# Stacked graph convolutions over nodes and edges, with residuals and normalisation

A Trainium2 kernel in raw Bass, and a series of changes to it. Each change is traced through the code, then its result is given.

The kernel builds edge and window tables, splits each convolution's weights into a rounded part and a remainder, and runs `fused_pass` over groups of 512 nodes. Each step takes one pair of edge tiles and one group: PE turns rows through PSUM, ScalarE writes the rounded halves, VectorE writes the remainders, and PE multiplies them. Projected edge tiles go into the 32-slot `ring`, up to `LEAD` pairs ahead of the group that uses them; `compare` builds `onehot`, and `add_up` collects the sums. GpSimd gathers edge rows and adds residuals, while SyncE loads and stores rows. Two halves of most buffers alternate by parity `s`, and counted semaphores order all five engines.

## The inputs

The reference program's inputs, by name, type and shape:

~~~text
x: float32 [100000, 128]
src: int32 [50000]
dst: int32 [50000]
L0_gnn_W1l: float32 [128, 128]
L0_gnn_b1l: float32 [128]
L0_gnn_W1r: float32 [128, 128]
L0_gnn_W2l: float32 [128, 128]
L0_gnn_b2l: float32 [128]
L0_gnn_W2r: float32 [128, 128]
L1_gnn_W1l: float32 [128, 256]
L1_gnn_b1: float32 [256]
L1_gnn_W1r: float32 [128, 256]
L1_gnn_W2l: float32 [256, 256]
L1_gnn_b2: float32 [256]
L1_gnn_W2r: float32 [256, 256]
L1_gnn_W3l: float32 [256, 128]
L1_gnn_b3: float32 [128]
L1_gnn_W3r: float32 [256, 128]
~~~

## The kernel

This version passes the check below. Parts that the changes do not touch are left out, as marked.

~~~python
from contextlib import ExitStack
import concourse.bass as bass
from concourse import mybir
ALU = mybir.AluOpType
ACT = mybir.ActivationFunctionType
F32 = mybir.dt.float32
F32R = mybir.dt.float32r
I32 = mybir.dt.int32
P = 128
T = 4
GROUP = P * T
EPS = 1e-5
NOWHERE = 1 << 28
RING = 32
LEAD = 6
BEHIND, AHEAD = 12, 5
class Counter:
    def __init__(self, sem, step=1):
        self.sem, self.step, self.base = sem, step, 0
    def at(self, k):
        return k * self.step + self.base
    def passed(self, k):
        self.base += k * self.step
class Program:
# ... lines 25 to 32 left out
    def counter(self, name, step=1):
        if name not in self.names:
            self.names[name] = Counter(self.ctx.enter_context(self.nc.semaphore(name)), step)
        return self.names[name]
    def sb(self, ctx, name, shape, dt=F32):
        return ctx.enter_context(self.nc.sbuf_tensor(f"{name}_{self.stage}", shape, dt))
    def ps(self, ctx, name, shape=(P, 512), dt=F32):
        return ctx.enter_context(self.nc.psum_tensor(f"{name}_{self.stage}", list(shape), dt))
# ... lines 41 to 50 left out
        def _(pool):
            pool.memset(pr.ident[:, :], 0.0).then_inc(s_zero.sem, 1)
            pool.memset(pr.ones[:, :], 1.0).then_inc(s_ones.sem, 1)
            pool.wait_ge(s_zero.sem, 1)
            pool.affine_select(out=pr.ident[:, :], in_=pr.ident[:, :], compare_op=ALU.not_equal, fill=1.0,
                               base=0, pattern=[[-1, P]], channel_multiplier=1).then_inc(s_ident.sem, 1)
            pool.wait_ge(s_ident.sem, 1)
            pool.wait_ge(s_ones.sem, 1)
def edge_tables(pr, src, dst):
    nc, E = pr.nc, pr.E
    J = pr.etiles
    C = -(-E // P)
# ... lines 63 to 71 left out
    rec_dram = nc.dram_tensor("rec_scratch", [P * C], F32, kind="Internal").ap()
    assert 2 * pr.groups >= J + 1, "two edge tiles a group, and one to spare"
    src1, dst1 = src, dst
    RB = -(-2 * pr.groups // P)
    rec_view = rec_dram
    pr.dst_rows = pr.sb(pr.ctx, "dst_rows", [P, RB, P])
    with ExitStack() as c:
# ... lines 79 to 102 left out
        def _(pool):
            pool.iota(pos[:, :], pattern=[[1, C]], base=0, channel_multiplier=C,
                      allow_small_or_imprecise_dtypes=True).then_inc(s_pos.sem, 1)
        n_loads = []
        @block.sync
        def _(sp):
            sp.wait_ge(s_fill.sem, 5)
            def load(to, frm):
                sp.dma_start(to, frm).then_inc(s_load.sem, 16)
                n_loads.append(1)
            def scan_layout(tile, shift):
# ... lines 114 to 129 left out
            sp.wait_ge(s_v.sem, K_REC)
            sp.dma_start(rec_view.rearrange("(p n) -> p n", n=C), key[:, :]).then_inc(s_rec.sem, 16)
            sp.wait_ge(s_rec.sem, 16)
            for b in range(RB):
# ... lines 134 to 137 left out
        N_LOADS = len(n_loads)
        @block.vector
        def _(v):
            def step(ins, k):
                ins.then_inc(s_v.sem, 1)
                v.wait_ge(s_v.sem, k)
# ... lines 144 to 189 left out
        def _(pe):
            pe.wait_ge(s_v.sem, 6)
            pe.matmul(pc[0:1, 0:P], first[:, C - 1:C], pr.ident[:, :], start=True, stop=True).then_inc(s_pe.sem, 1)
            pe.matmul(pc[0:1, P:2 * P], last[:, 0:1], pr.ident[:, :], start=True, stop=True).then_inc(s_pe.sem, 1)
            pe.wait_ge(s_v.sem, 13)
            for n in range(2):
                pe.matmul(pc[:, 2 * P + n:2 * P + n + 1], rows[:, n * P:(n + 1) * P], pr.ones[:, 0:1],
                          start=True, stop=True).then_inc(s_pe.sem, 1)
            pe.wait_ge(s_v.sem, 24)
            pe.wait_ge(s_rec.sem, 16 * (1 + RB))
            for bank, tile in enumerate((r_srcf, r_dstf, r_rec, r_out)):
                for b in range(RB):
                    n = min(P, J2 - b * P)
                    mm = pe.transpose(pt[bank][:, b * P:b * P + n], tile[0:n, b, :], pr.ident[0:n, 0:n])
            mm.then_inc(s_pe.sem, 1)
K_REC = 19
def window_tables(pr):
    nc, J, G, S = pr.nc, pr.etiles, pr.groups, pr.slots
    WB = pr.block
    B = S // WB
    RB = -(-2 * G // P)
    J2 = 2 * G
    moved = G * GROUP - pr.N
    dst_dram = nc.dram_tensor("dst_scratch", [RB * P, P], F32, kind="Internal").ap()
    slot_dram = nc.dram_tensor("slot_scratch", [S, 2], I32, kind="Internal").ap()
# ... lines 215 to 220 left out
    with ExitStack() as c:
# ... lines 222 to 244 left out
        LAST = 16 + 4 * B
        PER = 4
        @block.gpsimd
        def _(pool):
            pool.iota(pr.iota[:, :], pattern=[[1, P]], base=0, channel_multiplier=0,
                      allow_small_or_imprecise_dtypes=True)
            pool.iota(tile[:, :], pattern=[[WB, B]], base=0, channel_multiplier=1,
                      allow_small_or_imprecise_dtypes=True).then_inc(s_i.sem, 1)
            pool.wait_ge(s_v.sem, LAST)
            pool.wait_ge(s_d.sem, 16)
            for n in range(2 * B):
                pool.indirect_dma_start(got[:, n, :], None, dst_dram,
                                        bass.IndirectOffsetOnAxis(ap=column[:, n:n + 1], axis=0),
                                        bounds_check=RB * P - 1, oob_is_err=False).then_inc(s_g.sem, 16)
        @block.sync
        def _(sp):
            sp.dma_start(dst_dram.rearrange("(b p) q -> p b q", p=P), pr.dst_rows[:, :, :]).then_inc(s_d.sem, 16)
            sp.wait_ge(s_m.sem, 2)
            sp.dma_start(slot_dram.rearrange("(b p) s -> p b s", p=WB), slot[:, :, :]).then_inc(s_s.sem, 16)
            sp.wait_ge(s_s.sem, 16)
            sp.dma_start(pr.t_slot[:, :], slot_dram.rearrange("(a i) s -> a (i s)", a=1)).then_inc(s_s.sem, 16)
            sp.wait_ge(s_s.sem, 32)
        @block.tensor
        def _(pe):
            for b in range(RB):
                n = min(P, J2 - b * P)
                mm = pe.matmul(p_first[0:WB, b * P:b * P + n], pr.dst_rows[0:n, b, 0:1].to_broadcast([n, WB]),
                               pr.ident[0:n, 0:n], start=True, stop=True)
            mm.then_inc(s_pe.sem, 1)
            pe.wait_ge(s_v.sem, LAST)
            pe.matmul(p_bad[0:1, 0:1], bad_sum[:, :], pr.one_col[0:WB, :], start=True, stop=True).then_inc(s_pe.sem, 1)
            pe.wait_ge(s_x.sem, 2 * B)
            for n in range(2 * B):
                mm = pe.transpose(p_win[n // PER][:, (n % PER) * WB:(n % PER + 1) * WB], got[:, n, :],
                                  pr.ident[0:WB, 0:WB])
            mm.then_inc(s_pe.sem, 1)
        @block.vector
        def _(v):
            steps = []
            def step(ins):
                steps.append(ins)
                ins.then_inc(s_v.sem, 1)
                v.wait_ge(s_v.sem, len(steps))
            v.memset(pr.one_col[:, :], 1.0)
            v.wait_ge(s_i.sem, 1)
# ... lines 290 to 292 left out
            step(v.tensor_scalar(end[:, :], base[:, :], float(P), None, ALU.add))
            v.wait_ge(s_pe.sem, 1)
            step(v.tensor_copy(firsts[:, :], p_first[0:WB, 0:J2]))
            for b in range(B):
# ... lines 297 to 317 left out
            for n in range(2 * B):
                v.tensor_scalar(got[:, n, :], got[:, n, :], base[:, n // 2:n // 2 + 1], None,
                                ALU.subtract).then_inc(s_x.sem, 1)
            v.wait_ge(s_pe.sem, 3)
            v.tensor_copy(pr.odd[:, :], p_bad[0:1, 0:1])
            for n in range(2 * B):
                v.tensor_copy(t_win[:, (n // 2) * WB:(n // 2 + 1) * WB, n % 2],
                              p_win[n // PER][:, (n % PER) * WB:(n % PER + 1) * WB])
def weights(pr, convs):
# ... lines 327 to 331 left out
        cv["l2"] = pr.sb(pr.ctx, f"{n}_l2", [P, kt, 2, fo], F32R)
        cv["r2"] = pr.sb(pr.ctx, f"{n}_r2", [P, kt, 2, fo], F32R)
        cv["r_hi"], cv["r_lo"] = cv["r2"][:, :, 0, :], cv["r2"][:, :, 1, :]
        cv["bias"] = pr.sb(pr.ctx, f"{n}_bias", [P, fo])
        cv["bias2"] = pr.sb(pr.ctx, f"{n}_bias2", [2, 4, P], F32R)
    with ExitStack() as c:
        raw = pr.sb(c, "w_raw", [P, 2, 512])
        brow = pr.sb(c, "b_row", [2, 256])
        b_hi = pr.sb(c, "b_hi", [2, P], F32R)
        b_lo = pr.sb(c, "b_lo", [2, P])
        zero = pr.sb(c, "b_zero", [2, 4, P])
        r32 = pr.sb(c, "w_r32", [P, 2, 512])
        pw = [pr.ps(c, f"pw{i}") for i in range(2)]
        pbias = pr.ps(c, "pbias")
        s_in, s_pe, s_out, s_mid = (pr.counter("w_loaded", 16), pr.counter("w_turned"), pr.counter("w_done"),
                                    pr.counter("w_mid"))
        block = c.enter_context(nc.Block())
        @block.sync
        def _(sp):
            for i, cv in enumerate(convs):
                if i:
                    sp.wait_ge(s_out.sem, 2 * i)
                kt, fo = cv["w"], cv["f_out"]
                for m, key in enumerate(("Wl", "Wr")):
                    to = raw[:, m, 0:kt * fo].rearrange("p (k n) -> p k n", k=kt)
                    if cv["turned"]:
                        sp.dma_start(raw[:, m, 0:P], cv[key]).then_inc(s_in.sem, 16)
                    else:
                        sp.dma_start(to, cv[key].rearrange("(k p) n -> p k n", p=P)).then_inc(s_in.sem, 16)
                for n in range(2):
                    sp.dma_start(brow[n:n + 1, 0:fo], cv["b"].rearrange("(a n) -> a n", a=1)).then_inc(s_in.sem, 16)
        @block.tensor
        def _(pe):
            for i, cv in enumerate(convs):
                pe.wait_ge(s_in.sem, 64 * (i + 1))
                if i:
                    pe.wait_ge(s_out.sem, 2 * i)
                if cv["turned"]:
                    for m in range(2):
                        pe.transpose(pw[m][:, 0:P], raw[:, m, 0:P], pr.ident[:, :])
                pe.matmul(pbias[:, 0:cv["f_out"]], pr.ones[:, :], brow[0:1, 0:cv["f_out"]], start=True,
                          stop=True).then_inc(s_pe.sem, 1)
        @block.vector
        def _(v):
            v.memset(zero[:, :, :], 0.0)
            v.memset(r32[:, :, :], 1.0).then_inc(s_mid.sem, 1)
            v.wait_ge(s_mid.sem, 1)
            v.tensor_copy(pr.ones_r[:, :], r32[0:2, 0, 0:P]).then_inc(s_mid.sem, 1)
            v.wait_ge(s_mid.sem, 2)
            for i, cv in enumerate(convs):
                n = cv["w"] * cv["f_out"]
                v.wait_ge(s_pe.sem, i + 1)
                v.wait_ge(s_in.sem, 64 * (i + 1))
                left, right = (pw[0][:, 0:n], pw[1][:, 0:n]) if cv["turned"] else (raw[:, 0, 0:n], raw[:, 1, 0:n])
                kt, fo = cv["w"], cv["f_out"]
                cut = lambda t: t.rearrange("p (k n) -> p k n", k=kt)
                v.tensor_copy(cv["l32"][:, :, :], cut(left))
                v.tensor_copy(cv["bias"][:, :], pbias[:, 0:fo])
                v.tensor_copy(r32[:, 0, 0:n], left)
                v.tensor_copy(r32[:, 1, 0:n], right)
                v.tensor_copy(cv["l2"][:, :, 0, :], cut(left))
                v.tensor_copy(cv["r2"][:, :, 0, :], cut(right))
                v.tensor_copy(b_hi[:, :], brow[:, 0:P])
                v.tensor_copy(cv["bias2"][:, :, :], zero[:, :, :]).then_inc(s_mid.sem, 1)
                v.wait_ge(s_mid.sem, 2 * i + 3)
                for m, w2 in enumerate((cv["l2"], cv["r2"])):
                    v.tensor_tensor(w2[:, :, 1, :], cut(r32[:, m, 0:n]), w2[:, :, 0, :].bitcast(F32), ALU.subtract)
                v.tensor_tensor(b_lo[:, :], brow[:, 0:P], b_hi[:, :].bitcast(F32), ALU.subtract).then_inc(s_mid.sem, 1)
                v.wait_ge(s_mid.sem, 2 * i + 4)
                v.tensor_scalar(b_lo[:, :], b_lo[:, :], pr.ident[0:2, 1:2], None, ALU.mult).then_inc(s_out.sem, 1)
                v.wait_ge(s_out.sem, 2 * i + 1)
                for n in (0, 2):
                    ins = v.scalar_tensor_tensor(out=cv["bias2"][:, n, :], in0=b_hi[:, :].bitcast(F32),
                                                 scalar=pr.ident[0:2, 0:1], in1=b_lo[:, :],
                                                 op0=ALU.mult, op1=ALU.add)
                ins.then_inc(s_out.sem, 1)
def node_base(pr, g):
    return pr.N - GROUP if isinstance(g, int) and g == pr.groups - 1 else g * GROUP
def wait(eng, counter, k):
    if not isinstance(k, int) or k > 0:
        eng.wait_ge(counter.sem, counter.at(k))
def pairs(eng, first, end, body):
    turns = (end - first) // 3
    if turns > 0:
        with eng.Fori(0, turns) as turn:
            for n in range(3):
                body(turn * 3 + (first + n))
    for i in range(first + 3 * turns, end):
        body(i)
def fused_pass(pr, cv):
    nc, G = pr.nc, pr.groups
    kt, fo = cv["w"], cv["f_out"]
    narrow = fo == P
    U, per = 2, 2
    h, out, res = cv["h"], cv["out"], cv.get("res")
    norm = res is not None
    ZERO_OP = ALU.max if cv["relu"] else ALU.add
    FUNC = ACT.Relu if cv["relu"] else ACT.Copy
    with ExitStack() as c:
        rows_in = pr.sb(c, "f_rows_in", [P, 2, T, kt * P])
        t_hi = pr.sb(c, "f_t_hi", [P, 2, kt, GROUP], F32R)
        t_lo = pr.sb(c, "f_t_lo", [P, 2, kt, GROUP], F32R)
        onehot = pr.sb(c, "f_onehot", [P, 2, 2 * T, P], F32R)
        rows_out = pr.sb(c, "f_rows_out", [P, 2, T, fo])
        part = pr.sb(c, "f_part", [P, 2, T, P]) if narrow else None
        e_idx = pr.sb(c, "f_e_idx", [P, 2, 2], I32)
        e_rows = pr.sb(c, "f_e_rows", [P, 2, 2, kt * P])
        e_hi = pr.sb(c, "f_e_hi", [P, 2, kt, 2 * P], F32R)
        e_lo = pr.sb(c, "f_e_lo", [P, 2, kt, 2 * P], F32R)
# ... lines 441 to 456 left out
        rows_here = [pr.counter(f"f_rows_here{i}", 16) for i in range(2)]
        res_here = [pr.counter(f"f_res_here{i}", 16) for i in range(2)]
        stored = [pr.counter(f"f_stored{i}", 16) for i in range(2)]
        gathered = [pr.counter(f"f_gathered{i}", 32) for i in range(2)]
        names = ("turned", "hi", "lo", "onehot", "product", "copied", "part", "sum", "stats", "meanvar", "std",
                 "rstd", "shift", "normed", "index", "held", "eturned", "ehi", "elo", "eproduct", "ringhi",
                 "ringlo", "eps")
        (s_turned, s_hi, s_lo, s_onehot, s_product, s_copied, s_part, s_sum, s_stats, s_meanvar, s_std, s_rstd,
         s_shift, s_normed, s_index, s_held, s_eturned, s_ehi, s_elo, s_eproduct, s_ringhi, s_ringlo,
         s_eps) = [pr.counter("f_" + x) for x in names]
        s_done, per_group, late = (s_normed, 1, 2) if norm else (s_sum, U, 1)
        block = c.enter_context(nc.Block())
        def steps(eng, step):
            L = LEAD // 2
            for p in range(LEAD):
                step(None, p, p % 2, None, p // 2)
            for g in (0, 1):
                step(g, g + LEAD, g, 0, L)
            def pair(i):
                for s in range(2):
                    step(i * 2 + s, i * 2 + (s + LEAD), s, i, i + L)
            pairs(eng, 1, G // 2 - L - 1, pair)
            for g in (G - LEAD - 2, G - LEAD - 1):
                step(g, g + LEAD, g % 2, g // 2, g // 2 + L)
            for g in range(G - LEAD, G):
                step(g, None, g % 2, g // 2, None)
        def is_last(g):
            return isinstance(g, int) and g == G - 1
        def has(g, back):
            return g is not None and not (isinstance(g, int) and g < back)
        def turned_before(g, p):
            if p is None:
                return G - 1 if g == G - LEAD else None
            return None if isinstance(p, int) and p == 0 else p - 1
        def place(p, a):
            return ((p * 2 + a) % RING) * (2 * fo)
        def view(t, g, width):
            return t[bass.ds(node_base(pr, g), GROUP), 0:width].rearrange("(t p) f -> p t f", p=P)
        @block.sync
        def _(sp):
            def load_rows(g, s):
                wait(sp, s_turned, (g - 1) * kt)
                sp.dma_start(rows_in[:, s, :, :], view(h, g, kt * P)).then_inc(rows_here[s].sem, 16)
# ... lines 500 to 505 left out
                    wait(sp, stored[1 - s], G // 2)
                sp.dma_start(view(out, g, fo), rows_out[:, s, :, :]).then_inc(stored[s].sem, 16)
            for g in (0, 1):
                load_rows(g, g)
                if norm:
                    load_res(g, g)
            load_rows(2, 0)
            def step(g, s, more):
                if not (isinstance(g, int) and g >= G - 3):
                    load_rows(g + 3, 1 - s)
                if has(g, late):
                    store(g - late, (s - late) % 2)
                if more and norm:
                    load_res(g + 2, s)
            for g in (0, 1):
                step(g, g, True)
# ... lines 522 to 531 left out
        def _(pool):
            bound = pool.to_reg(pr.N - 1)
            def mark():
                return pool.tensor_tensor(held[:, :], pr.ones[:, 0:1], pr.ones[:, 0:1], ALU.mult)
# ... lines 536 to 539 left out
                                            bounds_check=bound, oob_is_err=False).then_inc(gathered[s].sem, 16)
            def refill(p, s):
                wait(pool, s_index, p + 1)
                wait(pool, s_held, p - 1)
                mark().then_inc(s_held.sem, 1)
                gather(s)
            def add_residual(g, s, i, u):
                here = slice(u * per, (u + 1) * per)
                if u == 0:
                    wait(pool, res_here[s], i + 1)
                wait(pool, s_copied, g * U + u + 1)
                pool.tensor_tensor(part[:, s, here, :], part[:, s, here, :], res_in[:, s, here, :],
                                   ALU.add).then_inc(s_part.sem, 1)
            def step(g, p, s, i, j):
                if norm and has(g, 1):
                    add_residual(g - 1, 1 - s, i - 1 + s, 1)
                if p is not None and not (isinstance(p, int) and p + 2 >= G):
                    refill(p + 2, s)
                if norm and g is not None:
                    add_residual(g, s, i, 0)
            mark().then_inc(s_held.sem, 1)
            for p in range(2):
                wait(pool, s_index, p + 1)
                gather(p)
            steps(pool, step)
            if norm:
                add_residual(G - 1, 1, G // 2 - 1, 1)
        @block.tensor
        def _(pe):
            def turn_edges(p, s, j):
                wait(pe, gathered[s], j + 1)
                wait(pe, s_elo, p)
                for k in range(kt):
                    for a in range(2):
                        at = (k * 2 + a) * P
                        mm = pe.transpose(e_turned[:, at:at + P], e_rows[:, s, a, k * P:(k + 1) * P], pr.ident[:, :])
                mm.then_inc(s_eturned.sem, 1)
            def turn_nodes(g, s, i):
                wait(pe, rows_here[s], i + 1)
                for k in range(kt):
                    wait(pe, s_lo, g * kt + k - 1)
                    bank = turned[(s * kt + k) % 2]
                    for t in range(T):
                        mm = pe.transpose(bank[:, t * P:(t + 1) * P], rows_in[:, s, t, k * P:(k + 1) * P],
                                          pr.ident[:, :])
                    mm.then_inc(s_turned.sem, 1)
            def places(g):
                _, at = nc.values_load_multi_w_load_instructions(
                    pr.t_slot[0:1, bass.ds(g * (2 * T), 2 * T)], engines=[mybir.EngineType.PE], min_val=0,
                    max_val=RING - 1, skip_runtime_bounds_check_because="they are numbers modulo RING")
                return at
            def multiply(g, s, at, banks):
                for u in banks:
                    wait(pe, s_onehot, g * U + u + 1)
                    if u == 0:
                        ready = g + LEAD - 2
                        wait(pe, s_lo, (g + 1) * kt)
                        wait(pe, s_ringlo, min(ready, G) if isinstance(g, int) else ready)
                    wait(pe, s_sum, g * U + u - 3)
                    bank = product[s * U + u]
                    if narrow:
                        pe.matmul(bank[:, :], pr.ones_r[:, :], cv["bias2"][:, :, :].rearrange("p a n -> p (a n)"),
# ... lines 602 to 622 left out
                    mm.then_inc(s_product.sem, 1)
            def project(p, s):
                wait(pe, s_elo, p + 1)
                wait(pe, s_ringlo, p)
                for a in range(2):
# ... lines 628 to 632 left out
                        mm = pe.matmul(to, e_lo[:, s, k, cols], cv["l2"][:, k, 0, :], start=False,
                                       stop=(k == kt - 1))
                mm.then_inc(s_eproduct.sem, 1)
            def step(g, p, s, i, j):
                if g is None and p == LEAD - 1:
                    turn_nodes(0, 0, 0)
                if g is not None:
                    at = places(g)
                    if not is_last(g):
                        turn_nodes(g + 1, 1 - s, i + s)
                    multiply(g, s, at, [0])
                q = turned_before(g, p)
                if q is not None:
                    project(q, 1 - s)
                if p is not None and not (isinstance(p, int) and p == G - 1):
                    turn_edges(p + 1, 1 - s, j + s)
                if g is not None:
                    multiply(g, s, at, [1])
            turn_edges(0, 0, 0)
            steps(pe, step)
        @block.scalar
        def _(act):
            def take_numbers(p, s):
                act.activation(e_idx[:, s, :], pr.t_src[:, bass.ds(p * 2, 2)], ACT.Copy).then_inc(s_index.sem, 1)
            def edges_hi(p, s):
                wait(act, s_eturned, p + 1)
                wait(act, s_eproduct, p - 1)
                act.activation(e_hi[:, s, :, :].rearrange("p k n -> p (k n)"), e_turned[:, 0:kt * 2 * P],
                               FUNC).then_inc(s_ehi.sem, 1)
            def nodes_hi(g, s):
                for k in range(kt):
                    wait(act, s_turned, g * kt + k + 1)
                    if k == 0:
                        wait(act, s_product, (g - 1) * U)
                    act.activation(t_hi[:, s, k, :], turned[(s * kt + k) % 2][:, :], FUNC).then_inc(s_hi.sem, 1)
            def copy_half(g, s, u):
                wait(act, s_product, g * U + u + 1)
                wait(act, s_sum, (g - 2) * U + u + 1)
                frm = product[s * U + u][:, :].rearrange("p (t a n) -> p t a n", t=per, a=2)[:, :, 0, :]
                act.activation(part[:, s, u * per:(u + 1) * per, :], frm, ACT.Copy).then_inc(s_copied.sem, 1)
            def ring_hi(p, s):
                wait(act, s_eproduct, p + 1)
                for a in range(2):
# ... lines 676 to 678 left out
            def deviation(g, s):
                wait(act, s_meanvar, g + 1)
                act.activation(std[:, s, :], mean_var[:, s, :, 1], ACT.Sqrt, bias=eps[:, :]).then_inc(s_std.sem, 1)
            def normalise(g, s, i):
                wait(act, s_shift, g + 1)
# ... lines 684 to 688 left out
            def step(g, p, s, i, j):
                if p is not None:
                    edges_hi(p, s)
                    if not (isinstance(p, int) and p + 2 >= G):
                        take_numbers(p + 2, s)
                if g is None and p == LEAD - 1:
                    nodes_hi(0, 0)
                if narrow and has(g, 1):
                    copy_half(g - 1, 1 - s, 1)
                if g is not None and not is_last(g):
                    nodes_hi(g + 1, 1 - s)
                if norm and has(g, 2):
                    normalise(g - 2, s, i - 1)
                if narrow and g is not None:
                    copy_half(g, s, 0)
                q = turned_before(g, p)
                if q is not None:
                    ring_hi(q, 1 - s)
                if norm and has(g, 1):
                    deviation(g - 1, 1 - s)
            if norm:
                wait(act, s_eps, 1)
            for p in range(2):
                take_numbers(p, p)
# ... lines 713 to 720 left out
        def _(v):
            def edges_lo(p, s):
                wait(v, s_ehi, p + 1)
                v.scalar_tensor_tensor(out=e_lo[:, s, :, :].rearrange("p k n -> p (k n)"),
                                       in0=e_turned[:, 0:kt * 2 * P], scalar=0.0,
                                       in1=e_hi[:, s, :, :].rearrange("p k n -> p (k n)").bitcast(F32),
                                       op0=ZERO_OP, op1=ALU.subtract).then_inc(s_elo.sem, 1)
            def nodes_lo(g, s):
                for k in range(kt):
                    wait(v, s_hi, g * kt + k + 1)
                    v.scalar_tensor_tensor(out=t_lo[:, s, k, :], in0=turned[(s * kt + k) % 2][:, :], scalar=0.0,
                                           in1=t_hi[:, s, k, :].bitcast(F32), op0=ZERO_OP,
                                           op1=ALU.subtract).then_inc(s_lo.sem, 1)
            def compare(g, s, u):
                n0, n = u * T, T
                wait(v, s_product, (g - 2) * U + u + 1)
                v.tensor_tensor(onehot[:, s, n0:n0 + n, :], pr.iota[:, :].unsqueeze(1).to_broadcast([P, n, P]),
                                pr.t_win2[:, bass.ds(g * (2 * T) + n0, n)].unsqueeze(2).to_broadcast([P, n, P]),
                                ALU.is_equal).then_inc(s_onehot.sem, 1)
            def add_up(g, s, i, u):
                n = g * U + u
                here = slice(u * per, (u + 1) * per)
                rows = total if norm else rows_out
                if u == 0 and norm:
                    wait(v, s_normed, g - 1)
                elif u == 0:
                    wait(v, stored[s], i)
                if narrow:
                    wait(v, s_part if norm else s_copied, n + 1)
                    halves = product[s * U + u][:, :].rearrange("p (t a n) -> p t a n", t=per, a=2)
                    v.tensor_tensor(rows[:, s, here, :], halves[:, :, 1, :], part[:, s, here, :],
                                    ALU.add).then_inc(s_sum.sem, 1)
                else:
                    wait(v, s_product, n + 1)
                    frm = product[s * U + u][:, :].rearrange("p (t f) -> p t f", f=fo)
                    v.tensor_tensor(rows[:, s, here, :], frm, cv["bias"][:, :].unsqueeze(1).to_broadcast([P, per, fo]),
                                    ALU.add).then_inc(s_sum.sem, 1)
            def moments(g, s):
                wait(v, s_sum, (g + 1) * U)
                for t in range(T):
                    ins = v.bn_stats(stats[:, s, t, :], total[:, s, t, :])
                ins.then_inc(s_stats.sem, 1)
            def aggregate(g, s):
                wait(v, s_stats, g + 1)
                v.memset(held_v[:, :], 0.0)
                for t in range(T):
                    ins = v.bn_aggr(mean_var[:, s, t, :], stats[:, s, t, :])
                ins.then_inc(s_meanvar.sem, 1)
            def inverse(g, s):
                wait(v, s_std, g + 1)
                v.reciprocal(rstd[:, s, :], std[:, s, :]).then_inc(s_rstd.sem, 1)
            def offset(g, s):
                wait(v, s_rstd, g + 1)
                v.scalar_tensor_tensor(out=shift[:, s, :], in0=mean_var[:, s, :, 0], scalar=-1.0,
                                       in1=rstd[:, s, :], op0=ALU.mult, op1=ALU.mult).then_inc(s_shift.sem, 1)
            def ring_lo(p, s):
                wait(v, s_ringhi, p + 1)
                for a in range(2):
                    ins = v.scalar_tensor_tensor(out=ring[:, bass.ds(place(p, a) + fo, fo)],
                                                 in0=e_product[:, a * fo:(a + 1) * fo],
                                                 scalar=pr.t_rec[:, bass.ds(p * 2 + a, 1)],
                                                 in1=ring[:, bass.ds(place(p, a), fo)].bitcast(F32),
                                                 op0=ALU.mult, op1=ALU.subtract)
                ins.then_inc(s_ringlo.sem, 1)
            def step(g, p, s, i, j):
                if norm and g is not None and not is_last(g):
                    compare(g + 1, 1 - s, 0)
                if norm and has(g, 2):
                    inverse(g - 2, s)
                if p is not None:
                    edges_lo(p, s)
                if norm and has(g, 2):
                    offset(g - 2, s)
                if g is None:
                    if p == LEAD - 1:
                        nodes_lo(0, 0)
                        compare(0, 0, 0)
                        compare(0, 0, 1)
                    if p > 0:
                        ring_lo(p - 1, 1 - s)
                    return
                if not is_last(g):
                    nodes_lo(g + 1, 1 - s)
                if has(g, 1):
                    add_up(g - 1, 1 - s, i - 1 + s, 1)
                if not norm and not is_last(g):
                    compare(g + 1, 1 - s, 0)
                if not is_last(g):
                    compare(g + 1, 1 - s, 1)
                if norm and has(g, 1):
                    moments(g - 1, 1 - s)
                if norm and has(g, 1):
                    aggregate(g - 1, 1 - s)
                if not norm:
                    add_up(g, s, i, 0)
                q = turned_before(g, p)
                if q is not None:
                    ring_lo(q, 1 - s)
                if norm:
                    add_up(g, s, i, 0)
            if norm:
                v.memset(eps[:, :], EPS).then_inc(s_eps.sem, 1)
            steps(v, step)
            if norm:
                inverse(G - 2, 0)
                offset(G - 2, 0)
            add_up(G - 1, 1, G // 2 - 1, 1)
            if norm:
                moments(G - 1, 1)
                aggregate(G - 1, 1)
                inverse(G - 1, 1)
                offset(G - 1, 1)
    for s in range(2):
        rows_here[s].passed(G // 2)
        stored[s].passed(G // 2)
        gathered[s].passed(G // 2)
        if norm:
            res_here[s].passed(G // 2)
# ... lines 839 to 841 left out
        q.passed(G * U)
    for q in (s_index, s_eturned, s_ehi, s_elo, s_eproduct, s_ringhi, s_ringlo):
        q.passed(G)
    s_held.passed(G - 1)
    if narrow:
        s_copied.passed(G * U)
    if norm:
        s_part.passed(G * U)
        s_eps.passed(1)
        for q in (s_stats, s_meanvar, s_std, s_rstd, s_shift, s_normed):
            q.passed(G)
def dense_pass(pr, cv):
    nc, G = pr.nc, pr.groups
    kt, fo = cv["w"], cv["f_out"]
    U = fo // P
    per = T // U
    h, out, res, relu = cv["h"], cv["out"], cv.get("res"), cv["relu"]
    with ExitStack() as c:
# ... lines 860 to 871 left out
        block = c.enter_context(nc.Block())
        def each(eng, body):
            body(0, 0, True)
            body(1, 1, True)
# ... lines 876 to 886 left out
        def _(sp):
            def load(g, s, first):
                if not first:
                    sp.wait_ge(s_t.sem, s_t.at((g - 1) * kt))
                sp.dma_start(rows_in[:, s, :, :], view(h, g, kt * P)).then_inc(s_in[s].sem, 16)
                if res is not None:
                    if not first:
                        sp.wait_ge(s_out.sem, s_out.at((g - 1) * U))
                    sp.dma_start(res_in[:, s, :, :], view(res, g, fo)).then_inc(s_res[s].sem, 16)
            def store(g, s):
                sp.wait_ge(s_out.sem, s_out.at((g + 1) * U))
                if isinstance(g, int) and g == G - 1:
                    sp.wait_ge(s_st[1 - s].sem, s_st[1 - s].at(G // 2))
                sp.dma_start(view(out, g, fo), rows_out[:, s, :, :]).then_inc(s_st[s].sem, 16)
# ... lines 901 to 916 left out
        def _(pe):
            def transposes(g, i, s):
                pe.wait_ge(s_in[s].sem, s_in[s].at(i + 1))
                for k in range(kt):
                    n = g * kt + k
# ... lines 922 to 928 left out
            def products(g, i, s):
                pe.wait_ge(s_lo.sem, s_lo.at((g + 1) * kt))
                for u in range(U):
                    n = g * U + u
                    bank = product[(s * U + u) % 4]
                    if not (isinstance(g, int) and g * U + u < 2 * U):
                        pe.wait_ge(s_out.sem, s_out.at(n - 2 * U + 1))
                    for tt in range(per):
                        t = u * per + tt
# ... lines 938 to 945 left out
            transposes(0, 0, 0)
            def both(g, i, s, more):
                if more:
                    transposes(g + 1, i + s, 1 - s)
# ... lines 950 to 958 left out
        def _(act):
            def body(g, s, first):
                for k in range(kt):
                    n = g * kt + k
                    act.wait_ge(s_t.sem, s_t.at(n + 1))
                    if not first and k == 0:
                        act.wait_ge(s_mm.sem, s_mm.at((g - 1) * U))
                    act.activation(t_hi[:, s, k, :], turned[(s * kt + k) % 2][:, :],
                                   ACT.Relu if relu else ACT.Copy).then_inc(s_hi.sem, 1)
            each(act, body)
        @block.vector
        def _(v):
            def halves(g, s):
                for k in range(kt):
                    n = g * kt + k
                    v.wait_ge(s_hi.sem, s_hi.at(n + 1))
                    v.scalar_tensor_tensor(out=t_lo[:, s, k, :], in0=turned[(s * kt + k) % 2][:, :],
                                           scalar=0.0, in1=t_hi[:, s, k, :].bitcast(F32),
                                           op0=ALU.max if relu else ALU.add,
                                           op1=ALU.subtract).then_inc(s_lo.sem, 1)
            def sums(g, i, s, first):
                for u in range(U):
                    n = g * U + u
# ... lines 982 to 1066 left out
        def _(v):
            def tile(j, first):
                col = bass.ds(j, 1)
                if not first:
                    v.wait_ge(s_add.sem, s_add.at(j))
                v.tensor_copy(i_src[:, :], pr.t_src[:, col])
                v.tensor_copy(rcol[:, :], pr.t_rec[:, col])
                v.tensor_copy(dcol[:, :], pr.t_dst[:, col])
                v.tensor_copy(i_out[:, :], pr.t_out[:, col]).then_inc(s_idx.sem, 1)
                v.wait_ge(s_idx.sem, s_idx.at(j + 1))
                v.wait_ge(s_got.sem, s_got.at(j + 1))
                v.tensor_scalar(scaled[:, :], rows[:, :], rcol[:, :], 0.0 if relu else None, ALU.mult,
                                ALU.max if relu else ALU.bypass).then_inc(s_v.sem, 1)
                v.wait_ge(s_pe.sem, s_pe.at(3 * j + 1))
                v.tensor_scalar(same[:, :], p_dst[:, 0:P], dcol[:, :], None, ALU.is_equal).then_inc(s_v.sem, 1)
                v.wait_ge(s_pe.sem, s_pe.at(3 * j + 2))
                v.tensor_copy(sums[:, :, :].rearrange("p k n -> p (k n)"), p_sum[:, 0:kt * P]).then_inc(s_v.sem, 1)
                v.wait_ge(s_pe.sem, s_pe.at(3 * j + 3))
                v.tensor_copy(proj[:, :], p_out[:, 0:fo]).then_inc(s_v.sem, 1)
            tile(0, True)
            with v.Fori(1, J) as j:
                tile(j, False)
        @block.tensor
        def _(pe):
            with pe.Fori(0, J) as j:
                pe.wait_ge(s_idx.sem, s_idx.at(j + 1))
                pe.matmul(p_dst[:, 0:P], dcol[:, :].to_broadcast([P, P]), pr.ident[:, :], start=True,
                          stop=True).then_inc(s_pe.sem, 1)
                pe.wait_ge(s_v.sem, s_v.at(4 * j + 2))
                for k in range(kt):
                    mm = pe.matmul(p_sum[:, k * P:(k + 1) * P], scaled[:, k * P:(k + 1) * P], same[:, :],
                                   start=True, stop=True)
                mm.then_inc(s_pe.sem, 1)
                pe.wait_ge(s_v.sem, s_v.at(4 * j + 3))
                for k in range(kt):
                    mm = pe.matmul(p_out[:, 0:fo], sums[:, k, :], cv["l32"][:, k, :], start=(k == 0),
                                   stop=(k == kt - 1))
                mm.then_inc(s_pe.sem, 1)
# ... lines 1105 to 1124 left out
        def view(t, g):
            return t[bass.ds(node_base(pr, g), GROUP), :].rearrange("(t p) f -> p t f", p=P)
# ... lines 1127 to 1135 left out
        def _(sp):
            def load(g, i, s):
                if not (isinstance(i, int) and i == 0):
                    sp.wait_ge(s_y.sem, s_y.at(g - 1))
                sp.dma_start(rows[:, s, :, :], view(frm, g)).then_inc(s_in[s].sem, 16)
            each(sp, load)
        @block.scalar
        def _(act):
            act.wait_ge(s_eps.sem, s_eps.at(1))
            def body(g, i, s):
                act.wait_ge(s_mv.sem, s_mv.at(g + 1))
                act.activation(std[:, s, :, 0], mv[:, s, :, 1], ACT.Sqrt, bias=eps[:, :]).then_inc(s_sd.sem, 1)
                act.wait_ge(s_y.sem, s_y.at(g + 1))
                if isinstance(g, int) and g == G - 1:
                    act.wait_ge(s_st[1 - s].sem, s_st[1 - s].at(G // 2))
                act.dma_start(view(to, g), done[:, s, :, :]).then_inc(s_st[s].sem, 16)
            each(act, body)
            for s in range(2):
                act.wait_ge(s_st[s].sem, s_st[s].at(G // 2))
        @block.vector
        def _(v):
            v.memset(eps[:, :], EPS).then_inc(s_eps.sem, 1)
            def body(g, i, s):
                v.wait_ge(s_in[s].sem, s_in[s].at(i + 1))
                for t in range(T):
                    ins = v.bn_stats(stats[:, s, t, :], rows[:, s, t, :])
                ins.then_inc(s_bn.sem, 1)
                v.wait_ge(s_bn.sem, s_bn.at(g + 1))
                v.memset(rstd[:, s, :, 0], 0.0)
                for t in range(T):
                    ins = v.bn_aggr(mv[:, s, t, :], stats[:, s, t, :])
                ins.then_inc(s_mv.sem, 1)
                v.wait_ge(s_sd.sem, s_sd.at(g + 1))
                v.reciprocal(rstd[:, s, :, 0], std[:, s, :, 0]).then_inc(s_rs.sem, 1)
                v.wait_ge(s_rs.sem, s_rs.at(g + 1))
                if not (isinstance(i, int) and i == 0):
                    v.wait_ge(s_st[s].sem, s_st[s].at(i))
                for t in range(T):
                    ins = v.tensor_scalar(done[:, s, t, :], rows[:, s, t, :], mv[:, s, t, 0:1], rstd[:, s, t, :],
                                          ALU.subtract, ALU.mult)
                ins.then_inc(s_y.sem, 1)
            each(v, body)
# ... lines 1178 to 1183 left out
def build(nc, x, src, dst, a_wl1, a_b1, a_wr1, a_wl2, a_b2, a_wr2, b_wl1, b_b1, b_wr1, b_wl2, b_b2, b_wr2,
          b_wl3, b_b3, b_wr3, out):
    N = x.shape[0]
    def scratch(name, width):
        return nc.dram_tensor(name, [N, width], F32, kind="Internal").ap()
# ... lines 1189 to 1220 left out
_INS = ["x", "src", "dst", "L0_gnn_W1l", "L0_gnn_b1l", "L0_gnn_W1r", "L0_gnn_W2l", "L0_gnn_b2l", "L0_gnn_W2r",
        "L1_gnn_W1l", "L1_gnn_b1", "L1_gnn_W1r", "L1_gnn_W2l", "L1_gnn_b2", "L1_gnn_W2r", "L1_gnn_W3l",
        "L1_gnn_b3", "L1_gnn_W3r"]
def kernel(**inputs):
# ... lines 1225 to 1230 left out
    for name in _INS:
        a = _np.ascontiguousarray(inputs[name])
        arrays[f"in_{name}_dram"] = a
        args.append(nc.dram_tensor(f"in_{name}_dram", a.shape, _mybir.dt.from_np(a.dtype), kind="ExternalInput").ap())
    shape = inputs["x"].shape
    args.append(nc.dram_tensor("out_0_dram", shape, F32, kind="ExternalOutput").ap())
# ... lines 1237 to 1240 left out
~~~

## The check

Each version is built for the chip and then run in the instruction-level simulator with its race detector on. The run must end, and the outputs must be finite and agree with the reference within bounds. A version can fail by a data race (a PSUM bank conflict among them), a semaphore race, a deadlock, NaN or inf, wrong values, a read of memory that it has not written, or a refusal by the build. The simulator fills memory that was never written with NaN and refuses most reads of bytes that still belong to an earlier tile.

## Change 1, to the kernel above

This one passes the check and is taken as given; a later change starts from it.

~~~diff
--- before.py
+++ after.py
@@ -10,10 +10,11 @@
 T = 4
 GROUP = P * T
 EPS = 1e-5
+WARM = 34
 NOWHERE = 1 << 28
 RING = 32
-LEAD = 6
-BEHIND, AHEAD = 12, 5
+LEAD = 8
+BEHIND, AHEAD = 12, 10
 class Counter:
     def __init__(self, sem, step=1):
         self.sem, self.step, self.base = sem, step, 0
~~~

## Change 2, on top of change 1

~~~diff
--- before.py
+++ after.py
@@ -411,14 +411,6 @@
 def wait(eng, counter, k):
     if not isinstance(k, int) or k > 0:
         eng.wait_ge(counter.sem, counter.at(k))
-def pairs(eng, first, end, body):
-    turns = (end - first) // 3
-    if turns > 0:
-        with eng.Fori(0, turns) as turn:
-            for n in range(3):
-                body(turn * 3 + (first + n))
-    for i in range(first + 3 * turns, end):
-        body(i)
 def fused_pass(pr, cv):
     nc, G = pr.nc, pr.groups
     kt, fo = cv["w"], cv["f_out"]
@@ -473,10 +465,9 @@
                 step(None, p, p % 2, None, p // 2)
             for g in (0, 1):
                 step(g, g + LEAD, g, 0, L)
-            def pair(i):
+            with eng.Fori(1, G // 2 - L - 1) as i:
                 for s in range(2):
                     step(i * 2 + s, i * 2 + (s + LEAD), s, i, i + L)
-            pairs(eng, 1, G // 2 - L - 1, pair)
             for g in (G - LEAD - 2, G - LEAD - 1):
                 step(g, g + LEAD, g % 2, g // 2, g // 2 + L)
             for g in range(G - LEAD, G):
@@ -584,6 +575,10 @@
                         mm = pe.transpose(bank[:, t * P:(t + 1) * P], rows_in[:, s, t, k * P:(k + 1) * P],
                                           pr.ident[:, :])
                     mm.then_inc(s_turned.sem, 1)
+            def warm_up():
+                for n in range(WARM):
+                    pe.matmul(product[0][:, 0:256], cv["r2"][:, 0, 0, 0:P],
+                              cv["r2"][:, 0, :, 0:P], start=True, stop=True)
             def places(g):
                 _, at = nc.values_load_multi_w_load_instructions(
                     pr.t_slot[0:1, bass.ds(g * (2 * T), 2 * T)], engines=[mybir.EngineType.PE], min_val=0,
@@ -593,7 +588,7 @@
                 for u in banks:
                     wait(pe, s_onehot, g * U + u + 1)
                     if u == 0:
-                        ready = g + LEAD - 2
+                        ready = g + LEAD - 1
                         wait(pe, s_lo, (g + 1) * kt)
                         wait(pe, s_ringlo, min(ready, G) if isinstance(g, int) else ready)
                     wait(pe, s_sum, g * U + u - 3)
@@ -637,16 +632,16 @@
             def step(g, p, s, i, j):
                 if g is None and p == LEAD - 1:
                     turn_nodes(0, 0, 0)
+                    warm_up()
                 if g is not None:
                     at = places(g)
                     if not is_last(g):
                         turn_nodes(g + 1, 1 - s, i + s)
                     multiply(g, s, at, [0])
-                q = turned_before(g, p)
-                if q is not None:
-                    project(q, 1 - s)
-                if p is not None and not (isinstance(p, int) and p == G - 1):
-                    turn_edges(p + 1, 1 - s, j + s)
+                if p is not None:
+                    project(p, s)
+                    if not (isinstance(p, int) and p == G - 1):
+                        turn_edges(p + 1, 1 - s, j + s)
                 if g is not None:
                     multiply(g, s, at, [1])
             turn_edges(0, 0, 0)
@@ -702,9 +697,8 @@
                     normalise(g - 2, s, i - 1)
                 if narrow and g is not None:
                     copy_half(g, s, 0)
-                q = turned_before(g, p)
-                if q is not None:
-                    ring_hi(q, 1 - s)
+                if p is not None:
+                    ring_hi(p, s)
                 if norm and has(g, 1):
                     deviation(g - 1, 1 - s)
             if norm:
@@ -767,10 +761,9 @@
                 for t in range(T):
                     ins = v.bn_aggr(mean_var[:, s, t, :], stats[:, s, t, :])
                 ins.then_inc(s_meanvar.sem, 1)
-            def inverse(g, s):
+            def scales(g, s):
                 wait(v, s_std, g + 1)
                 v.reciprocal(rstd[:, s, :], std[:, s, :]).then_inc(s_rstd.sem, 1)
-            def offset(g, s):
                 wait(v, s_rstd, g + 1)
                 v.scalar_tensor_tensor(out=shift[:, s, :], in0=mean_var[:, s, :, 0], scalar=-1.0,
                                        in1=rstd[:, s, :], op0=ALU.mult, op1=ALU.mult).then_inc(s_shift.sem, 1)
@@ -784,53 +777,41 @@
                                                  op0=ALU.mult, op1=ALU.subtract)
                 ins.then_inc(s_ringlo.sem, 1)
             def step(g, p, s, i, j):
-                if norm and g is not None and not is_last(g):
+                if g is not None and not is_last(g):
                     compare(g + 1, 1 - s, 0)
-                if norm and has(g, 2):
-                    inverse(g - 2, s)
                 if p is not None:
                     edges_lo(p, s)
-                if norm and has(g, 2):
-                    offset(g - 2, s)
                 if g is None:
                     if p == LEAD - 1:
                         nodes_lo(0, 0)
                         compare(0, 0, 0)
                         compare(0, 0, 1)
-                    if p > 0:
-                        ring_lo(p - 1, 1 - s)
+                    ring_lo(p, s)
                     return
+                if norm and has(g, 2):
+                    scales(g - 2, s)
                 if not is_last(g):
                     nodes_lo(g + 1, 1 - s)
+                    compare(g + 1, 1 - s, 1)
                 if has(g, 1):
                     add_up(g - 1, 1 - s, i - 1 + s, 1)
-                if not norm and not is_last(g):
-                    compare(g + 1, 1 - s, 0)
-                if not is_last(g):
-                    compare(g + 1, 1 - s, 1)
-                if norm and has(g, 1):
-                    moments(g - 1, 1 - s)
+                    if norm:
+                        moments(g - 1, 1 - s)
                 if norm and has(g, 1):
                     aggregate(g - 1, 1 - s)
-                if not norm:
-                    add_up(g, s, i, 0)
-                q = turned_before(g, p)
-                if q is not None:
-                    ring_lo(q, 1 - s)
-                if norm:
-                    add_up(g, s, i, 0)
+                add_up(g, s, i, 0)
+                if p is not None:
+                    ring_lo(p, s)
             if norm:
                 v.memset(eps[:, :], EPS).then_inc(s_eps.sem, 1)
             steps(v, step)
             if norm:
-                inverse(G - 2, 0)
-                offset(G - 2, 0)
+                scales(G - 2, 0)
             add_up(G - 1, 1, G // 2 - 1, 1)
             if norm:
                 moments(G - 1, 1)
                 aggregate(G - 1, 1)
-                inverse(G - 1, 1)
-                offset(G - 1, 1)
+                scales(G - 1, 1)
     for s in range(2):
         rows_here[s].passed(G // 2)
         stored[s].passed(G // 2)
~~~

This projects each edge pair one step earlier, in the step after the one that turns it, raises the awaited `ready` by one, adds `warm_up` matmuls, merges `inverse` and `offset` into `scales`, reorders VectorE's step and loops over single pairs. Two things are to be checked: whether the waits among `project`, `edges_lo`, `ring_hi` and `ring_lo` can all be met in program order, and whether `warm_up` leaves `product[0]` safe for the first `multiply`.

`turn_edges(0, 0, 0)` precedes `steps`, and step p turns pair p+1, so `s_eturned` p+1 comes from an earlier step. ScalarE's `edges_hi`, first in its step, then raises `s_ehi`, and VectorE's `edges_lo` raises `s_elo` to p+1. `project(p, s)` awaits that and `s_ringlo` p, from the end of VectorE's step p-1. Its `s_eproduct` frees `ring_hi(p, s)`, whose `s_ringhi` frees `ring_lo(p, s)`.

The calls in between also look back: `compare(g + 1, 1 - s, 0)` needs group g-1's first bank, `copy_half(g, s, 0)` needs `multiply(g, s, at, [0])`, which stands before `project`, and `scales` needs `deviation` from ScalarE's step g-1 and a reciprocal already issued. `ready` = g+7 needs pair g+6, finished in step g-2, or in the prologue's eight pairs for groups 0 and 1. Step g now projects pair g+8, into the slots of tiles 2g-16 and 2g-15, which lie behind the tile 2g-12 that `BEHIND` reaches from group g.

The 34 warm-up matmuls write 256 columns of `product[0]` and raise no semaphore. Its readers await `s_product`, raised only by `multiply`, later on the same in-order PE. That bank returns every second group with nothing clearing it, so `multiply` already starts its sums over old values.

Verdict: it passes the check.

Result: the version passed the check.

## Change 3, on top of change 2

~~~diff
--- before.py
+++ after.py
@@ -777,7 +777,7 @@
                                                  op0=ALU.mult, op1=ALU.subtract)
                 ins.then_inc(s_ringlo.sem, 1)
             def step(g, p, s, i, j):
-                if g is not None and not is_last(g):
+                if norm and g is not None and not is_last(g):
                     compare(g + 1, 1 - s, 0)
                 if p is not None:
                     edges_lo(p, s)
@@ -792,11 +792,15 @@
                     scales(g - 2, s)
                 if not is_last(g):
                     nodes_lo(g + 1, 1 - s)
-                    compare(g + 1, 1 - s, 1)
+                    if norm:
+                        compare(g + 1, 1 - s, 1)
                 if has(g, 1):
                     add_up(g - 1, 1 - s, i - 1 + s, 1)
                     if norm:
                         moments(g - 1, 1 - s)
+                if not norm and not is_last(g):
+                    compare(g + 1, 1 - s, 0)
+                    compare(g + 1, 1 - s, 1)
                 if norm and has(g, 1):
                     aggregate(g - 1, 1 - s)
                 add_up(g, s, i, 0)
~~~

In passes without `norm`, this moves both `compare` calls for the next group after `add_up` of the previous group's second half; passes with `norm` keep their order. Two things are to be checked: whether `add_up(g - 1, ...)` can complete without a `onehot` that VectorE has yet to write, and whether each `compare` still waits on `s_product` until the `onehot` half it overwrites has been read.

Without `norm`, `add_up(g - 1, 1 - s, i - 1 + s, 1)` awaits count 2g on `s_product`, or on `s_copied`, which ScalarE raises after `s_product` 2g. The second bank of group g-1 awaits `s_onehot` 2g. By the end of VectorE's step g-1 the `compare` calls for groups 0 to g have raised `s_onehot` to 2g+2: group 0 in the prologue, group 1 in step 0. Ahead of `add_up`, `nodes_lo(g + 1, 1 - s)` needs ScalarE's `nodes_hi`, which needs PE's turn at the start of step g and `s_product` 2g. PE's first bank of group g needs `s_onehot` 2g+1, also present. No wait reaches a `compare` still to be issued.

Group g+1 writes the half of `onehot` that group g-1 used. `wait(v, s_product, (g - 2) * U + u + 1)`, called with g+1, gives 2g-1 for u = 0 and 2g for u = 1. VectorE has moreover already passed `add_up`, hence `s_product` 2g, so both of group g-1's multiplications are complete. The two calls keep their order 0, 1, so each `s_onehot` count still names the same half.

Verdict: it passes the check.

Result: the version passed the check.

## Change 4, on top of change 2

~~~diff
--- before.py
+++ after.py
@@ -476,10 +476,6 @@
             return isinstance(g, int) and g == G - 1
         def has(g, back):
             return g is not None and not (isinstance(g, int) and g < back)
-        def turned_before(g, p):
-            if p is None:
-                return G - 1 if g == G - LEAD else None
-            return None if isinstance(p, int) and p == 0 else p - 1
         def place(p, a):
             return ((p * 2 + a) % RING) * (2 * fo)
         def view(t, g, width):
@@ -501,10 +497,9 @@
                 load_rows(g, g)
                 if norm:
                     load_res(g, g)
-            load_rows(2, 0)
             def step(g, s, more):
-                if not (isinstance(g, int) and g >= G - 3):
-                    load_rows(g + 3, 1 - s)
+                if more:
+                    load_rows(g + 2, s)
                 if has(g, late):
                     store(g - late, (s - late) % 2)
                 if more and norm:
@@ -777,7 +772,7 @@
                                                  op0=ALU.mult, op1=ALU.subtract)
                 ins.then_inc(s_ringlo.sem, 1)
             def step(g, p, s, i, j):
-                if g is not None and not is_last(g):
+                if norm and g is not None and not is_last(g):
                     compare(g + 1, 1 - s, 0)
                 if p is not None:
                     edges_lo(p, s)
@@ -792,9 +787,13 @@
                     scales(g - 2, s)
                 if not is_last(g):
                     nodes_lo(g + 1, 1 - s)
-                    compare(g + 1, 1 - s, 1)
+                    if norm:
+                        compare(g + 1, 1 - s, 1)
                 if has(g, 1):
                     add_up(g - 1, 1 - s, i - 1 + s, 1)
+                if not norm and not is_last(g):
+                    compare(g + 1, 1 - s, 0)
+                    compare(g + 1, 1 - s, 1)
                     if norm:
                         moments(g - 1, 1 - s)
                 if norm and has(g, 1):
~~~

This removes `turned_before`, loads rows two groups ahead instead of three, moves `compare` calls in passes without `norm` after `add_up`, and places the `moments` call after them. Two things are to be checked: whether `load_rows` fills each group's half of `rows_in` once and only after its earlier rows are turned, and whether `s_stats` reaches the count that each `aggregate` awaits.

SyncE loads groups 0 and 1 first; `load_rows(g + 2, s)` then awaits `s_turned` at `(g - 1) * kt` with g+2 put in, that is (g+1)*kt. Half s of `rows_in` held group g, and that count means all its kt blocks are turned. The call shares `more` with `load_res(g + 2, s)`, which `res_here[s].passed(G // 2)` counts at G/2 per half, the number of groups of one parity. The loads hold.

`s_stats` is raised only in `moments`. Its call in VectorE's `step` now lies under `if norm:` inside `if not norm and not is_last(g):`, and both conditions never hold together. The remaining call, `moments(G - 1, 1)`, follows `steps(v, step)`.

In a pass with `norm`, step 1 runs `add_up` for group 0 and then `aggregate(0, 0)`, which executes `wait(v, s_stats, g + 1)`: count 1 against 0 increments. The instruction that would raise it stands behind this wait on VectorE's own in-order queue. `s_meanvar` stays 0, ScalarE stops in `deviation`, and the pass deadlocks.

Verdict: it deadlocks.

Result: the version deadlocked.

~~~text
DeadlockException: Deadlock detected!
simulate(): machine quiescent with 15 timeline(s) still parked — deadlock:
  Core 0: DVE waits for an instruction of its own.
  The program has branches, so an instruction said to be still to come may never run.
  Core 0: DVE is stuck at I-5526 (Memset, kernel.py:755): f_stats (Sem138) is 0 and must be >= 1. DVE I-5965 (BNStats, kernel.py:751) would add 1, bu
~~~

## Change 5, on top of change 2

~~~diff
--- before.py
+++ after.py
@@ -476,10 +476,6 @@
             return isinstance(g, int) and g == G - 1
         def has(g, back):
             return g is not None and not (isinstance(g, int) and g < back)
-        def turned_before(g, p):
-            if p is None:
-                return G - 1 if g == G - LEAD else None
-            return None if isinstance(p, int) and p == 0 else p - 1
         def place(p, a):
             return ((p * 2 + a) % RING) * (2 * fo)
         def view(t, g, width):
@@ -501,10 +497,9 @@
                 load_rows(g, g)
                 if norm:
                     load_res(g, g)
-            load_rows(2, 0)
             def step(g, s, more):
-                if not (isinstance(g, int) and g >= G - 3):
-                    load_rows(g + 3, 1 - s)
+                if more:
+                    load_rows(g + 2, s)
                 if has(g, late):
                     store(g - late, (s - late) % 2)
                 if more and norm:
@@ -777,7 +772,7 @@
                                                  op0=ALU.mult, op1=ALU.subtract)
                 ins.then_inc(s_ringlo.sem, 1)
             def step(g, p, s, i, j):
-                if g is not None and not is_last(g):
+                if norm and g is not None and not is_last(g):
                     compare(g + 1, 1 - s, 0)
                 if p is not None:
                     edges_lo(p, s)
@@ -792,11 +787,15 @@
                     scales(g - 2, s)
                 if not is_last(g):
                     nodes_lo(g + 1, 1 - s)
-                    compare(g + 1, 1 - s, 1)
+                    if norm:
+                        compare(g + 1, 1 - s, 1)
                 if has(g, 1):
                     add_up(g - 1, 1 - s, i - 1 + s, 1)
                     if norm:
                         moments(g - 1, 1 - s)
+                if not norm and not is_last(g):
+                    compare(g + 1, 1 - s, 0)
+                    compare(g + 1, 1 - s, 1)
                 if norm and has(g, 1):
                     aggregate(g - 1, 1 - s)
                 add_up(g, s, i, 0)
~~~

This removes `turned_before`, loads rows two groups ahead instead of three, and in passes without `norm` moves both `compare` calls after `add_up`, leaving `moments` under `norm` beside `add_up`. Two things are to be checked: whether `onehot` for the next group is written in time for `multiply` without a cyclic wait, and whether `load_rows` loads every group once and overwrites only those rows of `rows_in` already turned.

`multiply` for group g+1 awaits `s_onehot` 2g+3 and 2g+4, in PE's step g+1. Without `norm`, VectorE issues the two `compare` calls that give those counts in step g, behind `add_up` for the second bank of group g-1. That `add_up` needs `s_product` 2g, and its multiplication needs `s_onehot` 2g, while 2g+2 was reached in step g-1. The `compare` waits, `s_product` 2g-1 and 2g, are then already met, and the matmuls reading group g-1's half of `onehot` are complete. With `norm`, `moments` still follows `add_up`, so `aggregate` finds `s_stats` at g.

SyncE loads groups 0 and 1, then in step g `load_rows(g + 2, s)` awaits `s_turned` (g+1)*kt, when all kt blocks of group g, the previous content of half s, are turned. That turn is in PE's step g-1, and group g+2 is turned in step g+1, so no cyclic wait arises. `more` also governs `load_res(g + 2, s)`, counted at G/2 per half by `res_here[s].passed(G // 2)`, so every group is loaded once. The printed code no longer calls `turned_before`.

Verdict: it passes the check.

Result: the version passed the check.
